# Rescheduling the next batch's group-norm statistics, normalisation and first projections across the last two head pairs of the attention stream

A Trainium2 kernel in raw Bass, reviewed for correctness before it was run.

## The reference

~~~python
import numpy as np
import jax
import jax.numpy as jnp
def _softmax(x, axis=-1):
    return jax.nn.softmax(x, axis=axis)
def _gelu(x):
    return jax.nn.gelu(x, approximate=True)
def _silu(x):
    return jax.nn.silu(x)
def _sigmoid(x):
    return jax.nn.sigmoid(x)
def _layernorm(x, axis=-1, eps=1e-5):
    m = jnp.mean(x, axis=axis, keepdims=True)
    v = jnp.var(x, axis=axis, keepdims=True)
    return (x - m) / jnp.sqrt(v + eps)
def _scatter_add(tgt, idx, src, axis=0):
    return tgt.at[idx].add(src)
def _segment_sum(src, seg, n):
    return jax.ops.segment_sum(src, seg, n)
kernel_name = 'mk_conv_seq_d1_conv_nchw512_e7a863'
def setup_inputs(seed: int = 0):
    np.random.seed(seed)
    _w = jnp.asarray
    def _rec_inputs():
        import jax
        import jax.numpy as jnp
        _gk = jax.random.key(seed)
        x = -0.0001732 + 1 * jax.random.normal(jax.random.fold_in(_gk, 1), (4, 512, 48, 48), jnp.float32)
        return x
    x = _rec_inputs()
    def _L0_conv_setup():
        import jax, jax.numpy as jnp
        import numpy as np
        import math
        C = 512
        N_HEADS = 8
        N_GROUPS = 32
        EPS = 1e-05
        key = jax.random.key(seed)
        k1, k2, k3 = jax.random.split(key, 3)
        B, H, W = (4, 48, 48)
        x = jax.random.normal(k1, (B, C, H, W), dtype=jnp.float32)
        gn_w = jnp.ones((C,), jnp.float32)
        gn_b = jnp.zeros((C,), jnp.float32)
        qkv_w = jax.random.normal(k2, (3 * C, C), jnp.float32) * (1.0 / math.sqrt(C))
        qkv_b = jnp.zeros((3 * C,), jnp.float32)
        proj_w = jax.random.normal(k3, (C, C), jnp.float32) * (1.0 / math.sqrt(C))
        proj_b = jnp.zeros((C,), jnp.float32)
        return {'x': x, 'gn_w': gn_w, 'gn_b': gn_b, 'qkv_w': qkv_w, 'qkv_b': qkv_b, 'proj_w': proj_w, 'proj_b': proj_b}
    _L0_conv_all = _L0_conv_setup()
    _L0_conv_in = {k: v for k, v in _L0_conv_all.items() if k in ('gn_w', 'gn_b', 'qkv_w', 'qkv_b', 'proj_w', 'proj_b', )}
    del _L0_conv_all
    return {
        "x": x,
        "L0_conv_gn_w": _L0_conv_in["gn_w"],
        "L0_conv_gn_b": _L0_conv_in["gn_b"],
        "L0_conv_qkv_w": _L0_conv_in["qkv_w"],
        "L0_conv_qkv_b": _L0_conv_in["qkv_b"],
        "L0_conv_proj_w": _L0_conv_in["proj_w"],
        "L0_conv_proj_b": _L0_conv_in["proj_b"],
    }
def reference(x, L0_conv_gn_w, L0_conv_gn_b, L0_conv_qkv_w, L0_conv_qkv_b, L0_conv_proj_w, L0_conv_proj_b):
    import jax
    import jax.numpy as jnp
    def _L0_conv_ref(x, gn_w, gn_b, qkv_w, qkv_b, proj_w, proj_b):
        import jax, jax.numpy as jnp
        import numpy as np
        import math
        C = 512
        N_HEADS = 8
        N_GROUPS = 32
        EPS = 1e-05
        b, c, h, w = x.shape
        T = h * w
        xf = x.reshape(b, c, T)
        xg = xf.reshape(b, N_GROUPS, c // N_GROUPS, T)
        mean = xg.mean(axis=(2, 3), keepdims=True)
        var = xg.var(axis=(2, 3), keepdims=True)
        xn = (xg - mean) * jax.lax.rsqrt(var + EPS)
        xn = xn.reshape(b, c, T) * gn_w[None, :, None] + gn_b[None, :, None]
        qkv = jnp.einsum('oc,bct->bot', qkv_w, xn) + qkv_b[None, :, None]
        ch = c // N_HEADS
        qkv = qkv.reshape(b * N_HEADS, 3 * ch, T)
        q, k, v = jnp.split(qkv, 3, axis=1)
        scale = 1.0 / math.sqrt(math.sqrt(ch))
        weight = jnp.einsum('bct,bcs->bts', q * scale, k * scale)
        weight = jax.nn.softmax(weight.astype(jnp.float32), axis=-1).astype(qkv.dtype)
        a = jnp.einsum('bts,bcs->bct', weight, v).reshape(b, c, T)
        hout = jnp.einsum('oc,bct->bot', proj_w, a) + proj_b[None, :, None]
        return (xn + hout).reshape(b, c, h, w)
    def _gn(v, G=32, eps=1e-5):
        B_, C_, H_, W_ = v.shape
        g = v.reshape(B_, G, C_ // G, H_, W_)
        m = jnp.mean(g, axis=(2, 3, 4), keepdims=True)
        s = jnp.var(g, axis=(2, 3, 4), keepdims=True)
        return ((g - m) / jnp.sqrt(s + eps)).reshape(v.shape)
    def _ln_c(v, eps=1e-6):
        m = jnp.mean(v, axis=1, keepdims=True)
        s = jnp.var(v, axis=1, keepdims=True)
        return (v - m) / jnp.sqrt(s + eps)
    def _ln_t(v, eps=1e-5):
        m = jnp.mean(v, axis=-1, keepdims=True)
        s = jnp.var(v, axis=-1, keepdims=True)
        return (v - m) / jnp.sqrt(s + eps)
    def _to_tokens(v):
        B_, C_, H_, W_ = v.shape
        return v.reshape(B_, C_, H_ * W_).transpose(0, 2, 1)
    def _from_tokens(t, like):
        B_, C_, H_, W_ = like.shape
        return t.transpose(0, 2, 1).reshape(B_, C_, H_, W_)
    x = _L0_conv_ref(x, L0_conv_gn_w, L0_conv_gn_b, L0_conv_qkv_w, L0_conv_qkv_b, L0_conv_proj_w, L0_conv_proj_b)
    return x
_drawn_inputs = setup_inputs
def setup_inputs(seed=0):
    import zlib
    import numpy as np
    out = dict(_drawn_inputs(seed))
    spreads = {'L0_conv_gn_w': (1.0, 0.2),
     'L0_conv_gn_b': (0.0, 0.1),
     'L0_conv_qkv_b': (0.0, 0.1),
     'L0_conv_proj_b': (0.0, 0.1)}
    factors = {}
    for name, (base, spread) in spreads.items():
        noise = np.random.default_rng([zlib.crc32(name.encode()), seed]).standard_normal(out[name].shape)
        drawn = base * np.exp(spread * noise) if base else spread * noise
        out[name] = jnp.asarray(drawn.astype(out[name].dtype))
    for name, factor in factors.items():
        out[name] = (out[name] * factor).astype(out[name].dtype)
    return out
~~~

## The kernel before

This version passed the check below.

Parts that the change does not touch are left out, as marked.

~~~python
import concourse.bass as bass
from concourse import mybir
from contextlib import ExitStack
def attention_block_program(nc, x, gn_w, gn_b, wqkv_t, bqk, bv, wproj_t, bproj, att, out):
    fp32 = mybir.dt.float32
    fp32r = mybir.dt.float32r
    ALU = mybir.AluOpType
    ACT = mybir.ActivationFunctionType
    AX = mybir.AxisListType
    B, C, T = x.shape
    H = 8
    D = C // H
    CT = C // 128
    GROUP = C // 32
    EPS = 1e-5
    SCALE = float(D) ** -0.5
    PAIRS = H // 2
    N = 384
    CH = T // N
    QT = N // 128
    KT = T // 128
    STEPS = KT * CH
    BSTEPS = PAIRS * STEPS
    GS = 2
    SLOTS = STEPS // GS
    BLOCKS = PAIRS * CH
    BLOCK_SLOTS = KT // GS
    ADDS = KT - 1
    VG = KT // 3
    RING = 8
    PRIMED = 1
    PJ = CH * CT
    XPARTS = 3
    XW = T // XPARTS
    XITEMS = CT * XPARTS
    PIECES = 4
    FIN_AFTER = 2
    AHEAD = KT + 6
    UNIT_KEYS = (256, 512)
    EARLY_Q = 2
    PROBS_PRIMED = AHEAD + 1
    INNER, LAST = range(2)
    PARTS = 4
    SPREAD = (((0, 0, 2), (1, 2, 4)), ((3, 0, 1), (4, 1, 2), (5, 2, 4)), ((6, 0, 1), (7, 1, 2), (8, 2, 4)))
    LAST_OWN_Q = (0, 1, 3, 4)
    LAST_NEXT_K = (24, 25, 27, 28, 31, 32)
    LAST_NEXT_Q = (33, 34)
    LAST_NEXT_V = (35, 36, 37, 39, 40, 41)
    STATS_AT, STATS_EVERY = 1, 2
    MEAN_SLOT, VAR_SLOT, COEF_SLOT = 13, 15, 18
    NORM_AT, NORM_EVERY = 39, 2
    COEF_AT = (PAIRS - 1) * (T // 128) * (T // N) // GS + COEF_SLOT
    SPLIT_AT = 43
    def kind_of(p):
        return LAST if p == PAIRS - 1 else INNER
    def batch_plan(more_batches):
        before, after = ([[] for _ in range(PAIRS * SLOTS)] for _ in range(2))
        def whole(at, s, key):
            at[s].append((key, 0, PARTS))
        for p in range(PAIRS):
            s0, kind = p * SLOTS, kind_of(p)
            own_q = [("q", p, c) for c in range(EARLY_Q, CH)]
            next_k = [("k", p + 1, c) for c in range(CH)]
            next_q = [("q", p + 1, c) for c in range(EARLY_Q)]
            next_v = [("v", p + 1, g) for g in range(VG)]
            if kind == INNER:
                for n, key in enumerate(own_q + next_k + next_q + next_v):
                    for s, a, b in SPREAD[n % 3]:
                        before[s0 + n // 3 * BLOCK_SLOTS + s].append((key, a, b))
            else:
                chunks = list(zip(own_q, LAST_OWN_Q))
                if more_batches:
                    chunks += [*zip(next_k, LAST_NEXT_K), *zip(next_q, LAST_NEXT_Q), *zip(next_v, LAST_NEXT_V)]
                    whole(before, s0 + MEAN_SLOT, ("groupmean", p + 1, 0))
                    whole(before, s0 + VAR_SLOT, ("groupvar", p + 1, 0))
                for key, s in chunks:
                    whole(before, s0 + s, key)
            for j in range(CH):
                if (p, j) != (PAIRS - 1, CH - 1):
                    whole(after, s0 + BLOCK_SLOTS * (j + 1) + FIN_AFTER, ("finish", p, j))
        return before, after
    def completed(items):
        return [key for key, _, b in items if b == PARTS]
    PLANS = [batch_plan(True), batch_plan(False)]
    TAIL = ("finish", PAIRS - 1, CH - 1)
    def stream_uses(plan):
        before, after = plan
        keys = [k for i in range(PAIRS * SLOTS) for k in completed(before[i] + after[i])] + [TAIL]
        return {k: n for n, k in enumerate(keys)}
    USES = [stream_uses(plan) for plan in PLANS]
    def prep_numbers(keys):
        return {k: n for n, k in enumerate(k for k in keys if k[0] in "qk")}
    PREPS = [prep_numbers(uses) for uses in USES]
    FIRST_BANKS = 5
    def first_order():
        order = [("groupmean", 0, 0), ("groupvar", 0, 0), ("bias", 0, 0), ("k", 0, 0), ("q", 0, 0)]
        for kc in range(CH):
            if kc + 1 < CH:
                order.append(("k", 0, kc + 1))
            order.append(("aux", 0, kc))
            order.append(("v", 0, kc))
            order += [("aux", qt, kc) for qt in range(1, QT)]
        for c in range(1, EARLY_Q):
            order.append(("q", 0, c))
        return order + [("aux", u // CH, u % CH) for u in range(QT * CH, AHEAD)]
    FIRST = first_order()
    FIRST_USES = {k: (n % FIRST_BANKS, n // FIRST_BANKS)
                  for n, k in enumerate(k for k in FIRST if k[0] != "aux")}
    FIRST_PREPS = prep_numbers(FIRST_USES)
    FIRST_UNITS = [k for k in FIRST if k[0] == "aux"]
    def first_count(bank):
        return sum(1 for k, _ in FIRST_USES.values() if k == bank)
    def use(b, last, key):
        return 0, first_count(0) + len(USES[0]) * b + USES[last][key]
    def prep_number(b, last, key):
        return len(FIRST_PREPS) + len(PREPS[0]) * b + PREPS[last][key]
    def unit_at(s, last):
        u = s + AHEAD
        if last and u >= BSTEPS:
            return None
        return u // STEPS, u % STEPS // CH, u % CH
    neg_rows = nc.dram_tensor("neg_rows", (2 * QT, 128), fp32, kind="Internal").ap()
    def ends_block(unit):
        _, qt, kc = unit
        return kc == CH - 1 and qt % QT == QT - 1
    def block_of(unit):
        p, qt, _ = unit
        return p * CH + qt // QT
    with ExitStack() as ctx:
        def sb(name, shape, dt=fp32):
            return ctx.enter_context(nc.sbuf_tensor(name, shape, dt))
        def sem(name):
            return ctx.enter_context(nc.semaphore(name))
        q_hi = sb("q_hi", [128, T], fp32r)
        q_lo = sb("q_lo", [128, T], fp32r)
        k_hi = [sb(f"k_hi{i}", [128, T], fp32r) for i in range(2)]
        k_lo = [sb(f"k_lo{i}", [128, T], fp32r) for i in range(2)]
        seeds = [sb(f"seeds{i}", [128, 2 * N]) for i in range(2)]
        xn = sb("xn", [128, CT, T])
        xtile = sb("xtile", [128, XPARTS, XW])
        vals = [sb(f"vals{i}", [128, KT, 128]) for i in range(2)]
        probs = sb("probs", [128, RING * 2 * N])
        denom = sb("denom", [128, 2, 2 * N])
        o_raw = sb("o_raw", [128, N])
        turned = sb("turned", [128, N])
        recip_cols = sb("recip_cols", [128, N // 32])
        recip = sb("recip", [128, N])
        o_norm = sb("o_norm", [128, N])
        wq = sb("wq", [128, CT, 128])
        wk = sb("wk", [128, CT, 128])
        wv = sb("wv", [128, CT, 128])
        wproj_hi = sb("wproj_hi", [128, CT, C], fp32r)
        wproj_lo = sb("wproj_lo", [128, CT, C], fp32r)
        att_hi0 = sb("att_hi0", [128, CT, N], fp32r)
        att_lo0 = sb("att_lo0", [128, CT, N], fp32r)
        att_raw1 = sb("att_raw1", [128, CT, N])
        groups = sb("groups", [128, 128])
        ones = sb("ones", [128, D])
        maxima = sb("maxima", [128, 2, KT, CH])
        neg_max = sb("neg_max", [128, 32])
        neg_cols = sb("neg_cols", [128, 32])
        bias_q = sb("bias_q", [128, H])
        bias_k = sb("bias_k", [128, H])
        spare = sb("spare", [128, 1])
        warm = sb("warm", [128, 1])
        small = sb("small", [128, 64])
        stats = sb("stats", [128, CH, 6])
        meanvar = sb("meanvar", [128, CT, 2])
        def cols(n):
            return small[:, CT * n:CT * (n + 1)]
        gw, gb, pb, bvs = cols(0), cols(1), cols(2), cols(3)
        next_a, next_b, res_a, res_b = cols(4), cols(5), cols(6), cols(7)
        dev, gmean, tmp, gvar, root, inv = cols(8), cols(9), cols(10), cols(11), cols(12), cols(13)
        def chunk(c):
            return slice(c * N, (c + 1) * N)
        def unit_keys(kc):
            start = kc // 2 * sum(UNIT_KEYS) + kc % 2 * UNIT_KEYS[0]
            return slice(start, start + UNIT_KEYS[kc % 2])
        def head(e):
            return slice(e * D, (e + 1) * D)
        def pair_bias(bias, p):
            return bias[:, p % PAIRS * 2:p % PAIRS * 2 + 1]
        def prob(s):
            return probs[:, s % RING * 2 * N:(s % RING + 1) * 2 * N]
        proj_sb = probs[:, 0:2 * CT * N].rearrange("p (o n) -> p o n", n=N)
        def xres(i):
            return probs[:, CT * N * (2 + i):CT * N * (3 + i)].rearrange("p (o n) -> p o n", n=N)
        def four(buf):
            return buf[:, 0:CT * N].rearrange("p (k n) -> p k n", n=N)
        last_keys = (PAIRS - 1) % 2
        att_raw = [four(xtile[:, :, :].rearrange("p a b -> p (a b)")), att_raw1[:, :, :]]
        att_hi = [att_hi0[:, :, :], four(k_hi[last_keys])]
        att_lo = [att_lo0[:, :, :], four(k_lo[last_keys])]
        wproj_full = xtile[:, :, :].rearrange("p a b -> p (a b)")[:, 0:CT * C].rearrange("p (k n) -> p k n", n=C)
        scores = ctx.enter_context(nc.psum_tensor("scores", [128, 2, 2, 512], fp32))
        oacc = ctx.enter_context(nc.psum_tensor("oacc", [128, 512], fp32))
        aux_banks = ctx.enter_context(nc.psum_tensor("aux_banks", [128, 2, 512], fp32))
        pool_bank = ctx.enter_context(nc.psum_tensor("pool_bank", [128, 512], fp32))
        def bank(u):
            k = u[0]
            return pool_bank[:, :] if k == 0 else scores[:, (k - 1) // 2, (k - 1) % 2, :]
        consts_in = sem("consts_in")
        wproj_in = sem("wproj_in")
        wproj_hi_ready = sem("wproj_hi_ready")
        wproj_lo_ready = sem("wproj_lo_ready")
        wq_in = sem("wq_in")
        wk_in = sem("wk_in")
        wv_in = sem("wv_in")
        x_in = [sem(f"x_in{i}") for i in range(XPARTS)]
        x0_in = [sem(f"x0_in{i}") for i in range(CT)]
        consts_made = sem("consts_made")
        masks_filled = sem("masks_filled")
        stats_taken = sem("stats_taken")
        stats_done = sem("stats_done")
        dev_ready = sem("dev_ready")
        root_ready = sem("root_ready")
        coefs_ready = sem("coefs_ready")
        shift_ready = sem("shift_ready")
        res_coefs_ready = sem("res_coefs_ready")
        chain = sem("chain")
        xn_ready = sem("xn_ready")
        bank_full = [sem(f"bank_full{i}") for i in range(FIRST_BANKS)]
        bank_free = [sem(f"bank_free{i}") for i in range(FIRST_BANKS)]
        hi_ready = sem("hi_ready")
        aux_full = sem("aux_full")
        aux_done = sem("aux_done")
        negated = sem("negated")
        neg_ready = sem("neg_ready")
        neg_out = sem("neg_out")
        seeds_in = [sem(f"seeds_in{i}") for i in range(2)]
        banks_opened = sem("banks_opened")
        seeded = sem("seeded")
        scores_full = sem("scores_full")
        probs_ready = sem("probs_ready")
        pv_done = sem("pv_done")
        added = sem("added")
        o_saved = sem("o_saved")
        cols_ready = sem("cols_ready")
        recip_ready = sem("recip_ready")
        o_normed = sem("o_normed")
        att_out = sem("att_out")
        att_back = [sem(f"att_back{i}") for i in range(2)]
        att_hi_ready = sem("att_hi_ready")
        att_lo_ready = sem("att_lo_ready")
        xres_in = [sem(f"xres_in{i}") for i in range(2)]
        proj_full = sem("proj_full")
        proj_saved = sem("proj_saved")
        out_ready = sem("out_ready")
        stored = [sem(f"stored{i}") for i in range(2)]
        block = ctx.enter_context(nc.Block())
        def first_batch(k):
            return k == 0
        def wait_full(engine, u):
            engine.wait_ge(bank_full[u[0]], u[1] + 1)
        def wait_free(engine, u):
            engine.wait_ge(bank_free[u[0]], u[1] + 1)
        def units_done(b, s):
            return AHEAD + BSTEPS * b + s + 1
        def fin_steps(j):
            t = GS * (BLOCK_SLOTS * (j + 1) + FIN_AFTER) + GS
            return [t + i for i in range(PIECES)]
        def pieces_at():
            at = {}
            for p in range(PAIRS):
                for j in range(CH):
                    if (p, j) != (PAIRS - 1, CH - 1):
                        for i, t in enumerate(fin_steps(j)):
                            at.setdefault(p * STEPS + t, []).append((p * CH + j, i))
            return at
        PIECES_AT = pieces_at()
        def put_at():
            return {p * STEPS + fin_steps(j)[-1]: p * CH + j for p in range(PAIRS) for j in range(CH)
                    if (p, j) != (PAIRS - 1, CH - 1)}
        PUT_AT = put_at()
        LAST_S0 = (PAIRS - 1) * STEPS
        STATS_STEPS = {LAST_S0 + STATS_AT + STATS_EVERY * n: n for n in range(XITEMS)}
        NORM_STEPS = {LAST_S0 + NORM_AT + NORM_EVERY * n: n for n in range(XITEMS)}
        @block.sync
        def _(sp):
            def load_weights(dst, p, col, signal):
                for i in range(2):
                    src = wqkv_t.rearrange("(k c) h n -> c k h n", c=128)[:, :, bass.ds(2 * p + i, 1), col:col + D]
                    sp.dma_start(dst[:, :, head(i)], src.rearrange("c k h n -> c k (h n)")).then_inc(signal, 16)
            def load_x(b, m):
                if m < XITEMS:
                    i, part = m // XPARTS, m % XPARTS
                else:
                    part, i = (m - XITEMS) // CT, (m - XITEMS) % CT
                buf = m % XPARTS
                sp.dma_start(xtile[:, buf, :], x[bass.ds(b, 1), i * 128:(i + 1) * 128, part * XW:(part + 1) * XW]
                             .rearrange("b c t -> (b c) t")).then_inc(x_in[buf], 16)
            def send_max(n, blk):
                par = blk % 2
                sp.wait_ge(neg_ready, n + 1)
                for i in range(4):
                    sp.dma_start(neg_rows[:, 32 * i:32 * (i + 1)],
                                 neg_cols[32 * i:32 * i + 2 * QT, :]).then_inc(neg_out, 16)
                sp.wait_ge(neg_out, 64 * (n + 1))
                if n >= 2:
                    sp.wait_ge(seeded, PRIMED + KT * (n - 1))
                sp.dma_start(seeds[par][:, :], neg_rows.rearrange("r q -> (r q)").partition_broadcast(128))\
                  .then_inc(seeds_in[par], 16)
            def put_block(b, blk):
                p, j = blk // CH, blk % CH
                sp.wait_ge(o_normed, PRIMED + BLOCKS * b + blk + 1)
                sp.dma_start(att[p, :, chunk(j)], o_norm[:, :]).then_inc(att_out, 16)
            def stream(b, last):
                before, _ = PLANS[last]
                nb = b + 1
                for s in range(BSTEPS):
                    p, t = s // STEPS, s % STEPS
                    kind = kind_of(p)
                    if s == LAST_S0 and not last:
                        sp.wait_ge(xn_ready, XITEMS * (b + 1))
                        for m in range(XPARTS):
                            load_x(nb, m)
                    if s in STATS_STEPS and not last:
                        n = STATS_STEPS[s]
                        sp.wait_ge(stats_taken, XITEMS * (b + 1) + n + 1)
                        load_x(nb, n + XPARTS)
                    if s in NORM_STEPS and not last and NORM_STEPS[s] + XPARTS < XITEMS:
                        n = NORM_STEPS[s]
                        sp.wait_ge(xn_ready, XITEMS * (b + 1) + n + 1)
                        load_x(nb, XITEMS + n + XPARTS)
                    unit = unit_at(s, last)
                    if unit is not None and ends_block(unit):
                        blk = block_of(unit)
                        send_max(BLOCKS * b + blk, blk)
                    if s in PUT_AT:
                        blk = PUT_AT[s]
                        put_block(b, blk)
                        if blk == BLOCKS - 4:
                            sp.wait_ge(xn_ready, XITEMS * (b + 1 if last else b + 2))
                            sp.wait_ge(att_out, PRIMED + 16 * (BLOCKS * b + blk + 1))
                            load_att(b, 0)
                            load_att(b, 1)
                        elif blk == BLOCKS - 2:
                            sp.wait_ge(att_out, PRIMED + 16 * (BLOCKS * b + blk + 1))
                            load_next_att(b, 0)
                    if s % GS < GS - 1:
                        continue
                    for key in completed(before[s // GS]):
                        if key == ("q", p, CH - 1) and not (last and p == PAIRS - 1):
                            wait_full(sp, use(b, last, key))
                            load_weights(wq, (p + 1) % PAIRS, 0, wq_in)
                        elif key == ("k", p + 1, CH - 1) and not (last and p >= PAIRS - 2):
                            wait_full(sp, use(b, last, key))
                            load_weights(wk, (p + 2) % PAIRS, D, wk_in)
                        elif key == ("v", p + 1, VG - 1) and not (last and p >= PAIRS - 2):
                            wait_full(sp, use(b, last, key))
                            load_weights(wv, (p + 2) % PAIRS, 2 * D, wv_in)
            def load_att(b, tc):
                i = tc % 2
                sp.dma_start(att_raw[i], att[:, :, chunk(tc)].rearrange("k c t -> c k t")).then_inc(att_back[i], 16)
            def load_next_att(b, tc):
                sp.wait_ge(att_lo_ready, CT * (CH * b + tc + 1))
                load_att(b, tc + 2)
            def chan(ap, b, tc):
                return ap[bass.ds(b, 1), :, chunk(tc)].rearrange("b (k c) t -> c (b k) t", c=128)
            def projection(b):
                sp.wait_ge(pv_done, PRIMED + BSTEPS * (b + 1))
                sp.wait_ge(added, PRIMED + ADDS * BLOCKS * (b + 1))
                for tc in range(2):
                    sp.dma_start(xres(tc), chan(x, b, tc)).then_inc(xres_in[tc], 16)
                for tc in range(CH):
                    i = tc % 2
                    if tc == 2:
                        sp.wait_ge(att_out, PRIMED + 16 * BLOCKS * (b + 1))
                    if tc + 3 < CH:
                        load_next_att(b, tc + 1)
                    if tc == 0:
                        put_block(b, BLOCKS - 1)
                    sp.wait_ge(out_ready, PRIMED + PJ * b + CT * (tc + 1))
                    sp.dma_start(chan(out, b, tc), xres(i)).then_inc(stored[i], 16)
                    if tc + 2 < CH:
                        sp.wait_ge(stored[i], PRIMED + 16 * (CH // 2 * b + tc // 2 + 1))
                        sp.dma_start(xres(i), chan(x, b, tc + 2)).then_inc(xres_in[i], 16)
            for s in (att_out, stored[0], stored[1]):
                sp.sem_inc(s, PRIMED)
            for i in range(CT):
                sp.dma_start(xn[:, i, :], x[0, i * 128:(i + 1) * 128, :]).then_inc(x0_in[i], 16)
            load_weights(wk, 0, D, wk_in)
            load_weights(wq, 0, 0, wq_in)
            for dst, src in ((gw, gn_w), (gb, gn_b), (pb, bproj), (bvs, bv)):
                sp.dma_start(dst, src).then_inc(consts_in, 16)
            for dst, r in ((bias_q, 0), (bias_k, D)):
                for e in range(2):
                    sp.dma_start(dst[head(e), 0:H - e], bqk[r:r + D, e:H]).then_inc(consts_in, 16)
            load_weights(wv, 0, 2 * D, wv_in)
            sp.dma_start(wproj_full, wproj_t.rearrange("(k c) n -> c k n", c=128)).then_inc(wproj_in, 16)
            wait_full(sp, FIRST_USES["k", 0, CH - 1])
            load_weights(wk, 1, D, wk_in)
            wait_full(sp, FIRST_USES["v", 0, VG - 1])
            load_weights(wv, 1, 2 * D, wv_in)
            send_max(0, 0)
            sp.wait_ge(wproj_lo_ready, 1)
            def batch(b, last):
                stream(b, last)
                projection(b)
            for b in range(B):
                batch(b, b == B - 1)
            for i in range(2):
                sp.wait_ge(stored[i], PRIMED + 16 * (CH // 2) * B)
            sp.wait_ge(att_out, PRIMED + 16 * BLOCKS * B)
            for par in range(2):
                sp.wait_ge(seeds_in[par], 16 * BLOCKS // 2 * B)
            for signal in (wq_in, wk_in, wv_in):
                sp.wait_ge(signal, 32 * PAIRS * B)
        @block.tensor
        def _(pe):
            mm = nc.tensor.matmul
            def bank_for(u):
                if u[1] > 0:
                    pe.wait_ge(bank_free[u[0]], u[1])
                return bank(u)
            def filled(ins, u):
                ins.then_inc(bank_full[u[0]], 1)
            def prep(w, c, u, since=0, until=PARTS):
                to = bank(u) if since else bank_for(u)
                for k in range(CT * since // PARTS, CT * until // PARTS):
                    for e in range(2):
                        last = mm(to[head(e), 0:N], w[:, k, head(e)], xn[:, k, chunk(c)],
                                  start=(k == 0), stop=(k == CT - 1))
# ... lines 424 to 472 left out
            def make_pv(s, b, last):
                p, t = s // STEPS, s % STEPS
                kt = t % KT
                if t == 0 and p > 0:
                    wait_free(pe, use(b, last, ("v", p, VG - 1)))
                pe.wait_ge(probs_ready, PROBS_PRIMED + BSTEPS * b + s + 1)
# ... lines 479 to 484 left out
            def unit_of_step(s, b, last):
# ... lines 486 to 488 left out
                p, qt, kc = unit
                if kc == 0 and qt % QT == 0:
                    if qt == 0:
                        wait_free(pe, use(b, last, ("k", p, CH - 1)))
                    wait_free(pe, use(b, last, ("q", p, qt // QT)))
                max_unit(AHEAD + BSTEPS * b + s, p, qt, kc)
            def behind(key, since, until, b, last):
# ... lines 496 to 502 left out
                elif kind == "k":
                    if since == 0:
                        pe.wait_ge(wk_in, 32 * (pairs + 1))
                    if p == PAIRS and i % 2 == 0:
                        pe.wait_ge(xn_ready, XITEMS * (b + 1) + CT * (i // 2 + 1))
                    prep(wk, i, u, since, until)
                elif kind == "v":
# ... lines 510 to 512 left out
                elif kind == "finish":
                    finish(b, p * CH + i, u)
                elif kind == "groupmean":
                    group_mean(b + 1, u)
                else:
                    group_var(b + 1, u)
            def stream(b, last):
                before, after = PLANS[last]
                pe.wait_ge(proj_saved, PRIMED + PJ * b)
                for i in range(PAIRS * SLOTS):
                    first, second = GS * i, GS * i + 1
                    unit_of_step(first, b, last)
                    make_scores(first, b)
                    make_scores(second, b)
                    unit_of_step(second, b, last)
                    for key, since, until in before[i]:
                        behind(key, since, until, b, last)
                    if i:
# ... lines 531 to 536 left out
            def projection(b, last):
                pe.wait_ge(wproj_lo_ready, 1)
                for tc in range(CH):
                    i = tc % 2
                    if tc == 1:
                        finish(b, BLOCKS - 1, use(b, last, TAIL))
                        if not last:
                            wait_free(pe, use(b, last, ("v", PAIRS, VG - 1)))
                    for low in range(2):
# ... lines 546 to 548 left out
                        for ot in range(CT):
                            n = tc * CT + ot
                            if not low and n >= 4:
                                pe.wait_ge(proj_saved, PRIMED + PJ * b + n - 3)
                            for w, a in products:
                                for k in range(CT):
                                    ins = mm(scores[:, n // 2 % 2, n % 2, 0:N], w[:, k, ot * 128:(ot + 1) * 128],
                                             a[:, k, :], start=(not low and w is wproj_hi and k == 0),
                                             stop=(low == 1 and k == CT - 1))
                            if low:
                                ins.then_inc(proj_full, 1)
# ... lines 560 to 562 left out
            for key in FIRST:
                kind, i, j = key
                u = FIRST_USES.get(key)
                if kind == "groupmean":
                    group_mean(0, u)
                elif kind == "groupvar":
                    group_var(0, u)
                elif kind == "bias":
# ... lines 571 to 586 left out
                else:
                    if j == 0 and i % QT == 0:
                        wait_free(pe, FIRST_USES["q", 0, i // QT])
                    if i == 0:
# ... lines 591 to 602 left out
        def _(act):
# ... lines 604 to 614 left out
            def normalize(n, k):
                part, i = n // CT, n % CT
                to = xn[:, i, part * XW:(part + 1) * XW]
                tile = to
                if not first_batch(k):
                    tile = xtile[:, n % XPARTS, :]
                    act.wait_ge(x_in[n % XPARTS], 16 * (2 * CT * (k - 1) + (XITEMS + n) // XPARTS + 1))
                act.wait_ge(coefs_ready, k + 1)
                a(to, tile, ACT.Identity, scale=next_a[:, i:i + 1], bias=next_b[:, i:i + 1]).then_inc(xn_ready, 1)
# ... lines 624 to 656 left out
            def behind(key, b, last):
# ... lines 658 to 663 left out
                elif kind == "v":
                    v_group(vals[p % 2], i, u)
                elif kind == "groupvar":
                    sqrt(u)
            def stream(b, last):
                before, after = PLANS[last]
                for i in range(PAIRS * SLOTS):
                    for s in range(GS * i, GS * i + GS):
                        exponentials(s, b)
                    for s in range(GS * i + 2, min(GS * i + 4, BSTEPS)):
                        seed(s, b)
                    for key in completed(before[i]):
                        behind(key, b, last)
                    if i and i % BLOCK_SLOTS == 0:
                        save_o(b, i // BLOCK_SLOTS - 1)
                    for key in completed(after[i]):
                        behind(key, b, last)
                    for s in range(GS * i, GS * i + GS):
                        if s in NORM_STEPS and not last:
                            if NORM_STEPS[s] == 0:
                                wait_full(act, use(b, last, ("q", PAIRS - 1, CH - 1)))
                            normalize(NORM_STEPS[s], b + 1)
                    n = i - (PAIRS - 1) * SLOTS - SPLIT_AT
                    if 0 <= n < CT:
                        att_high(b, 0, slice(n, n + 1))
                save_o(b, BLOCKS - 1)
            def projection(b, last):
                att_high(b, 1)
                act.wait_ge(res_coefs_ready, b + 1)
                for n in range(PJ):
# ... lines 694 to 698 left out
                    a(proj_sb[:, n % 8, :], scores[:, n // 2 % 2, n % 2, 0:N], ACT.Identity,
                      bias=res_b[:, n % CT:n % CT + 1]).then_inc(proj_saved, 1)
                    if n % CT == CT - 1 and n // CT + 2 < CH:
                        att_high(b, n // CT + 2)
                    if n == PJ - 3 and not last:
                        seed(0, b + 1, PRIMED + PJ * b + n + 1)
                    if n == PJ - 1 and not last:
                        seed(1, b + 1, PRIMED + PJ * b + n + 1)
            act.sem_inc(probs_ready, PROBS_PRIMED)
            for s in (o_saved, proj_saved, seeded):
                act.sem_inc(s, PRIMED)
            sqrt(FIRST_USES["groupvar", 0, 0])
            for n in range(XITEMS):
                normalize(n, 0)
            act.wait_ge(consts_in, 128)
# ... lines 714 to 734 left out
        def _(dve):
            v = nc.vector
            NORM_LINKS = 7
# ... lines 738 to 741 left out
            def unit_max(n, qt, kc, rows_negated):
                dve.wait_ge(aux_full, n + 1)
                if kc == 0 and qt % QT == 0 and rows_negated is not None:
                    dve.wait_ge(neg_ready, rows_negated)
                v.tensor_reduce(maxima[:, :, qt, kc], aux_banks[:, :, 0:UNIT_KEYS[kc % 2]], AX.X, ALU.max)\
# ... lines 747 to 758 left out
            def take_stats(n, k):
# ... lines 760 to 764 left out
                else:
                    tile = xtile[:, part, :]
                    dve.wait_ge(x_in[part], 16 * (2 * CT * (k - 1) + i + 1))
                if part == 0 and (i or not first_batch(k)):
                    dve.wait_ge(stats_done, CT * k + i)
                for c in range(2):
# ... lines 771 to 779 left out
            def deviations(k, u):
                at = NORM_LINKS * k
                wait_full(dve, u)
                if not first_batch(k):
                    dve.wait_ge(coefs_ready, k)
                v.tensor_tensor(dev, meanvar[:, :, 0], bank(u)[:, 0:CT], ALU.subtract)
# ... lines 786 to 792 left out
            def coefs(k):
# ... lines 794 to 800 left out
                link(v.tensor_tensor(inv, inv, tmp, ALU.mult), at + 5)
                if not first_batch(k):
                    dve.wait_ge(res_coefs_ready, k)
                v.tensor_tensor(next_a, inv, gw, ALU.mult).then_inc(chain, 1)
# ... lines 805 to 844 left out
            def behind(key, b, last):
# ... lines 846 to 849 left out
                elif kind == "k":
                    low_part(k_hi[p % 2], k_lo[p % 2], i, pair_bias(bias_k, p), u,
                             prep_number(b, last, key))
                elif kind == "groupmean":
                    deviations(b + 1, u)
                elif kind == "groupvar":
                    group_variance(u)
            def stream(b, last):
                before, _ = PLANS[last]
                for i in range(PAIRS * SLOTS + 1):
                    for s in range(GS * i, min(GS * i + GS, BSTEPS)):
                        unit_of_step(s, b, last)
                        if s % GS == 0 and i:
                            for key in completed(before[i - 1]):
                                behind(key, b, last)
                        for blk, piece in PIECES_AT.get(s, ()):
                            take_recip(b, blk, use(b, last, ("finish", blk // CH, blk % CH)), piece)
                        if s in STATS_STEPS and not last:
                            take_stats(STATS_STEPS[s], b + 1)
                    if i == PAIRS * SLOTS:
                        for key in completed(before[i - 1]):
                            behind(key, b, last)
                    if i == COEF_AT and not last:
                        coefs(b + 1)
                    n = i - (PAIRS - 1) * SLOTS - SPLIT_AT - 1
                    if 0 <= n < CT:
                        att_low(b, 0, slice(n, n + 1))
            def projection(b, last):
# ... lines 878 to 880 left out
                for n in range(PJ):
                    tc, ot = n // CT, n % CT
                    i = tc % 2
                    if ot == 0 and 0 < tc < CH - 1:
                        att_low(b, tc + 1)
                    if ot == 0:
# ... lines 887 to 894 left out
            v.memset(neg_max[:, :], 0.0).then_inc(consts_made, 1)
            for n in range(XITEMS):
                take_stats(n, 0)
            deviations(0, FIRST_USES["groupmean", 0, 0])
            group_variance(FIRST_USES["groupvar", 0, 0])
            dve.wait_ge(consts_in, 128)
            coefs(0)
# ... lines 902 to 963 left out
def kernel(**inputs):
# ... lines 965 to 969 left out
    B, C, HH, WW = x.shape
    H, CT = 8, C // 128
    D = C // H
# ... lines 973 to 987 left out
    aps = {n: nc.dram_tensor(n, v.shape, mybir.dt.from_np(v.dtype), kind="ExternalInput").ap()
           for n, v in arrays.items()}
    att = nc.dram_tensor("att", (CT, 128, HH * WW), fp32, kind="Internal").ap()
    out = nc.dram_tensor("out", (B, C, HH * WW), fp32, kind="ExternalOutput").ap()
# ... lines 992 to 995 left out
~~~

## The change

The change spreads the preparation of the next batch more evenly under the attention stream. Loading x, its statistics, the group mean and variance matmuls and the coefficients move from the last head pair into the one before it. Normalisation can then start at step 18 of the last pair. The last pair's own q chunks and the next batch's k, q and v projections are cut into small parts over consecutive slots, so that no single slot holds TensorE long.

~~~diff
--- before.py
+++ after.py
@@ -41,16 +41,16 @@
     PROBS_PRIMED = AHEAD + 1
     INNER, LAST = range(2)
     PARTS = 4
     SPREAD = (((0, 0, 2), (1, 2, 4)), ((3, 0, 1), (4, 1, 2), (5, 2, 4)), ((6, 0, 1), (7, 1, 2), (8, 2, 4)))
-    LAST_OWN_Q = (0, 1, 3, 4)
-    LAST_NEXT_K = (24, 25, 27, 28, 31, 32)
-    LAST_NEXT_Q = (33, 34)
-    LAST_NEXT_V = (35, 36, 37, 39, 40, 41)
-    STATS_AT, STATS_EVERY = 1, 2
-    MEAN_SLOT, VAR_SLOT, COEF_SLOT = 13, 15, 18
-    NORM_AT, NORM_EVERY = 39, 2
-    COEF_AT = (PAIRS - 1) * (T // 128) * (T // N) // GS + COEF_SLOT
+    LAST_OWN_Q = (((0, 0, 2), (1, 2, 4)), ((3, 0, 2), (4, 2, 4)), ((5, 0, 2), (6, 2, 4)), ((7, 0, 2), (8, 2, 4)))
+    LAST_RUNS = ((13, (1, 1, 2)), (16, (1, 1, 1, 1)),
+                 *((r + d, n) for r in (21, 30, 39) for d, n in ((0, (1, 1, 2)), (3, (1, 1, 2)), (6, (2, 2)))),
+                 *((r, (2, 2)) for r in (48, 50, 52)))
+    STATS_AT, STATS_EVERY = 44, 2
+    MEAN_SLOT, VAR_SLOT, COEF_SLOT = 38, 47, 49
+    NORM_AT, NORM_EVERY = 18, 2
+    COEF_AT = (PAIRS - 2) * SLOTS + COEF_SLOT
     SPLIT_AT = 43
     def kind_of(p):
         return LAST if p == PAIRS - 1 else INNER
     def batch_plan(more_batches):
@@ -67,15 +67,20 @@
                 for n, key in enumerate(own_q + next_k + next_q + next_v):
                     for s, a, b in SPREAD[n % 3]:
                         before[s0 + n // 3 * BLOCK_SLOTS + s].append((key, a, b))
             else:
-                chunks = list(zip(own_q, LAST_OWN_Q))
+                for key, parts in zip(own_q, LAST_OWN_Q):
+                    for s, a, b in parts:
+                        before[s0 + s].append((key, a, b))
                 if more_batches:
-                    chunks += [*zip(next_k, LAST_NEXT_K), *zip(next_q, LAST_NEXT_Q), *zip(next_v, LAST_NEXT_V)]
-                    whole(before, s0 + MEAN_SLOT, ("groupmean", p + 1, 0))
-                    whole(before, s0 + VAR_SLOT, ("groupvar", p + 1, 0))
-                for key, s in chunks:
-                    whole(before, s0 + s, key)
+                    for key, (s, parts) in zip(next_k + next_q + next_v, LAST_RUNS):
+                        done = 0
+                        for n in parts:
+                            before[s0 + s].append((key, done, done + n))
+                            s, done = s + 1, done + n
+            if p == PAIRS - 2 and more_batches:
+                whole(before, s0 + MEAN_SLOT, ("groupmean", PAIRS, 0))
+                whole(before, s0 + VAR_SLOT, ("groupvar", PAIRS, 0))
             for j in range(CH):
                 if (p, j) != (PAIRS - 1, CH - 1):
                     whole(after, s0 + BLOCK_SLOTS * (j + 1) + FIN_AFTER, ("finish", p, j))
         return before, after
@@ -272,9 +277,10 @@
             return {p * STEPS + fin_steps(j)[-1]: p * CH + j for p in range(PAIRS) for j in range(CH)
                     if (p, j) != (PAIRS - 1, CH - 1)}
         PUT_AT = put_at()
         LAST_S0 = (PAIRS - 1) * STEPS
-        STATS_STEPS = {LAST_S0 + STATS_AT + STATS_EVERY * n: n for n in range(XITEMS)}
+        STATS_S0 = (PAIRS - 2) * STEPS
+        STATS_STEPS = {STATS_S0 + STATS_AT + STATS_EVERY * n: n for n in range(XITEMS)}
         NORM_STEPS = {LAST_S0 + NORM_AT + NORM_EVERY * n: n for n in range(XITEMS)}
         @block.sync
         def _(sp):
             def load_weights(dst, p, col, signal):
@@ -309,9 +315,9 @@
                 nb = b + 1
                 for s in range(BSTEPS):
                     p, t = s // STEPS, s % STEPS
                     kind = kind_of(p)
-                    if s == LAST_S0 and not last:
+                    if s == STATS_S0 and not last:
                         sp.wait_ge(xn_ready, XITEMS * (b + 1))
                         for m in range(XPARTS):
                             load_x(nb, m)
                     if s in STATS_STEPS and not last:
~~~

## The check

The check is the build for the chip, then a run in the instruction-level simulator with its race detector on. The run must end, and the outputs must be finite and agree with the reference within bounds. The ways it can end:

A. it passes
B. a data race: two accesses to the same memory (SBUF, PSUM or DRAM) that nothing orders, a PSUM bank conflict among them
C. a semaphore race: a wait that different increments can meet, or an increment or clear that is not ordered with a wait and can change what the wait sees
D. deadlock or hang: instructions wait on each other for ever, whether the build finds the cycle, the simulator stops, or the run times out
E. NaN or inf turns up in an output or on the way
F. wrong values: finite, but they differ from the reference by more than the check allows
G. a read of memory that was never written or still holds another tile's data, or an access out of bounds
H. the build refuses the kernel: no space, an operand or instruction that the hardware rules do not allow, or a check of the builder such as low-precision accumulation
I. the chip stops the program with an error

## The review, before the run

Constants: KT=18, CH=6, STEPS=108, SLOTS=54, BLOCK_SLOTS=9, AHEAD=24, XITEMS=12. The new pieces start in pair 2, whose first slot is 108 and first step 216.

**Pool bank, the riskiest resource.** Every streamed key uses bank 0 (`use` returns `0, ...`). Each use must wait for the previous use's `bank_free`, as `bank_for` does. DVE takes a key of slot i-1 in its iteration i, and only after `unit_of_step(s, b, last)` for s=2i. That call waits for `aux_full`, which PE raises at the start of its own slot i. So a key in `before[i]` that DVE frees cannot be followed by another bank-0 use in the same slot i.

The old tables obey this:
- Finishes sit in `after` at local slots 2, 11, 20, 29, 38 and 47.
- SPREAD leaves slot 2 of each block empty.
- The old last-pair lists skip 2, 11, 20, 29 and 38, and never reach 47.
- The new LAST_OWN_Q and LAST_RUNS also skip all six.

`MEAN_SLOT, VAR_SLOT = 38, 47` do not. Pair 2 has `("finish", 2, 3)` in `after` at 9·4+2 = 38 and `("finish", 2, 4)` at 47.

Batch 0, global slot 146 (steps 292 and 293):
- PE issues the units of both steps. `aux_full` reaches 24+294 = 318.
- PE issues groupmean from `before[146]`, then the PV work, then finish (2,3) from `after[146]`. The finish is the very next use of bank 0, so it waits until groupmean's use is freed.
- Groupmean's reader is `deviations` on DVE. It is reached at i=147, s=294, after `unit_of_step(294)`, which waits `aux_full` ≥ 24+294+1 = 319.
- PE issues that unit only at the top of slot 147, behind the blocked finish.

PE waits for DVE and DVE waits for PE. ACT has no visible groupmean branch that could free the bank. Slot 47 repeats the pattern with groupvar.

This rests on three things in omitted lines: finish calling `bank_for(u)`, `after[i]` running inside slot i, and DVE's unit number matching PE's. The names, the `before[i] + after[i]` order in `stream_uses`, and `units_done` all support them. If finish did not wait, it would overwrite the bank under DVE's read instead.

**xtile.** Loads at STATS_S0 wait `xn_ready`. Later loads wait `stats_taken` n+1 or `xn_ready` n+1. Statistics end at local step 66 and load items up to m=14; normalisation loads the other nine. `load_att(b, 0)` still waits `XITEMS * (b + 2)`. Safe.

**xn.** The first normalise of the next batch waits for the full of `("q", PAIRS - 1, CH - 1)`. That key completes in slot 8, and normalise starts at step 18, slot 9. PE issues q in order, so all old readers are done. Safe.

**Next k chunks.** Chunk 0 starts at slot 13 and needs four normalised items, which ACT issues in slots 9 to 12. Chunk 2 starts at slot 21 and needs eight, issued by slot 16. Chunk 4 starts at slot 27 and needs twelve, issued by slot 20. Safe.

**Parts.** Every run sums to 4. There are 14 runs for 6+2+6 keys. Runs do not overlap, the last ends at slot 53, and no finish falls inside one. Use numbering follows issue order.

**Coefficients.** `coefs` at pair 2 slot 49 comes after groupvar at 47. `next_a` was read by the previous normalise, ordered through `xn_ready`, SP and `x_in`. The `res_coefs_ready` wait is kept; its producer is in omitted code, a smaller doubt.

**Shapes, dtypes, numerics.** Unchanged; only the order of work moves.

Least trust: `MEAN_SLOT` at 38, in the same slot as a finish. A slot free of finishes would need room in `before`, or the finish would have to move one slot later.

A 6%, B 3%, C 1%, D 87%, E 0.5%, F 1%, G 0.5%, H 0.5%, I 0.5%.
Forecast: D.

## The result

The version deadlocked.

~~~text
DeadlockException: Deadlock detected!
simulate(): machine quiescent with 42 timeline(s) still parked — deadlock:
  core 0 I-298: parked on SemWait { wait: SyncWait { sync_type: semaphore, id: 152, ant_name: Some("o_normed"), wait_mode: sem_ge_imm, wait_value: Some(17), wait_reg: None }, receive_overhead_ns: 0 }
  core 0 I-32339: parked on SemWait { wait: SyncWait { sync_type: semaphore, id: 145, ant_name: Some("scores_full"), wait_mode: sem_ge_imm, wait_value: Some(295), wait_reg: None }, receive_overhead_ns: 8 }
  core 0 I-32342: parked on DeviceAcquire { device: Engine { engine: Activation, component: WAIT_STAGE }, role: OTHER, parts: DeviceParts { mask: 65535, mode: 0 } }
  core 0 I-43395: parked on SemWait { wait: SyncWait { sync_type: semaphore, id: 136, ant_name: Some("aux_full"), wait_mode: sem_ge_imm, wait_value: Some(319), wait_reg: None }, receive_overhead_ns: 7 }
  core 0 I-43397: parked on DeviceAcquire { device: Engine { engine: DVE, component: WAIT_STAGE }, role: OTHER, parts: DeviceParts { mask: 65535, mode: 0 } }
  core 0 I-49369: parked on SemWait { wait: SyncWait { sync_type: semaphore, id: 146, ant_name: Some("probs_ready"), wait_mode: sem_ge_imm, wait_value: Some(320), wait_reg: None }, receive_overhead_ns: 8 }
  core 0 I-6445: parked on DeviceAcquire { device: Engine { engine: PE, component: WAIT_STAGE }, role: OTHER, parts: DeviceParts { mask: 65535, mode: 0 } }
  core 0 I-6445: parked on SemWait { wait: SyncWait { sync_type: semaphore, id: 130, ant_name: Some("bank_free0"), wait_mode: sem_ge_imm, wait_value: Some(69), wait_reg: None }, receive_overhead_ns: 29 }
  core 0 I-6446: parked on DeviceAcquire { device: Engine { engine: PE, component: WAIT_STAGE }, role: OTHER, parts: DeviceParts { mask: 65535, mode: 0 } }
  core 0 I-6448: parked on DeviceAcquire { device: Engine { engine: PE, component: WAIT_STAGE }, role: OTHER, parts: DeviceParts { mask: 65535, mode: 0 } }
  core 0 I-6449: parked on DeviceAcquire { device: Engine { engine: PE, component: WAIT_STAGE }, role: OTHER, parts: DeviceParts { mask: 65535, mode: 0 } }
  core 0 I-6451: parked on DeviceAcquire { device: Engine { engine: PE, component: WAIT_STAGE }, role: OTHER, parts: DeviceParts { mask: 65535, mode: 0 } }
  core 0 I-6452: parked on DeviceAcquire { device: Engine { engine: PE, component: WAIT_STAGE }, role: OTHER, parts: DeviceParts { mask: 65535, mode: 0 } }
  core 0 I-6453: parked on DeviceAcquire { device: Engine { engine: PE, component: WAIT_STAGE }, role: OTHER, parts: DeviceParts { mask: 65535, mode: 0 } }
[cut]
~~~

## The repair

A later version passed the same check. Against the failing version:

~~~diff
--- before.py
+++ after.py
@@ -854,33 +854,39 @@
                 if kind == "q":
                     low_part(q_hi, q_lo, i, pair_bias(bias_q, p), u, prep_number(b, last, key))
                 elif kind == "k":
                     low_part(k_hi[p % 2], k_lo[p % 2], i, pair_bias(bias_k, p), u,
                              prep_number(b, last, key))
                 elif kind == "groupmean":
                     deviations(b + 1, u)
                 elif kind == "groupvar":
                     group_variance(u)
+            def low_parts(items):
+                return [key for key in completed(items) if key[0] in "qk"]
             def stream(b, last):
                 before, _ = PLANS[last]
                 for i in range(PAIRS * SLOTS + 1):
                     for s in range(GS * i, min(GS * i + GS, BSTEPS)):
                         unit_of_step(s, b, last)
                         if s % GS == 0 and i:
-                            for key in completed(before[i - 1]):
+                            for key in low_parts(before[i - 1]):
                                 behind(key, b, last)
                         for blk, piece in PIECES_AT.get(s, ()):
                             take_recip(b, blk, use(b, last, ("finish", blk // CH, blk % CH)), piece)
                         if s in STATS_STEPS and not last:
                             take_stats(STATS_STEPS[s], b + 1)
                     if i == PAIRS * SLOTS:
-                        for key in completed(before[i - 1]):
+                        for key in low_parts(before[i - 1]):
                             behind(key, b, last)
+                    else:
+                        for key in completed(before[i]):
+                            if key[0] not in "qk":
+                                behind(key, b, last)
                     if i == COEF_AT and not last:
                         coefs(b + 1)
                     n = i - (PAIRS - 1) * SLOTS - SPLIT_AT - 1
                     if 0 <= n < CT:
                         att_low(b, 0, slice(n, n + 1))
             def projection(b, last):
                 att_low(b, 1)
                 for piece in range(PIECES):
                     take_recip(b, BLOCKS - 1, use(b, last, TAIL), piece)
~~~

## Which parts matter

Each of these was run through the same check:

- only the part of the repair at lines 863 to 863 (from `def stream(b, last):`) of the failing version: deadlocked, as before
- the repair without its part at lines 869 to 869 (from `for key in completed(before[i - 1]):`) of the failing version: failed with a data race ("RaceCondition: Single-core race (core 0) / READ(small) without proper synchronization with prior op WRITE(small) which is DVE instruction #545, but this READ is only synchronized with DVE instructions through #542. / Prior Instruction I-43406 : DVE TensorTensor wait:S[coefs_ready]>=1 out=[dt.float32@small_set+32:[[64, 128], [1, 4]]] in=[dt.float32@meanvar_set:[[8, 128], [2, 4]], dt.float32@pool_bank_set:[[512, 128], [1, 4]]] op=AluOpType.subtract ")
- the repair without its part at lines 876 to 878 (from `for key in completed(before[i - 1]):`) of the failing version: deadlocked, as before

## Why

The fault is `MEAN_SLOT` in `MEAN_SLOT, VAR_SLOT = 38, 47`, which puts groupmean in `before` of pair `PAIRS - 2` in the slot of a finish, together with the late slot in which DVE serves it. All streamed keys share bank 0, because `use` returns `0, ...`.

Pair 2 starts at slot 2·54 = 108, so groupmean sits in `before[146]`. The finish of block (2, 3) sits in `after` at 108 + 9·4 + 2 = 146, the same slot.

In code order, PE's slot 146 (steps 292 and 293) issues the units of both steps, then groupmean, then finish (2, 3). Only in slot 147 does it issue the unit of step 294. DVE's iteration 146 takes the units of steps 292 and 293. Its iteration 147 first takes the unit of step 294, and only then runs `for key in completed(before[i - 1]):`, which calls `deviations`.

So PE stands at the finish, waiting for groupmean's bank to be freed. DVE holds that release, but it comes after a wait for a unit that PE issues behind the finish.

The numbers in the message agree:

- **PE, `bank_free0` ≥ 69.** `FIRST_USES` puts numbers 0, 5, 10 and 15 on bank 0, four uses. Before finish (2, 3) the plan holds 36 keys of pairs 0 and 1, 13 of pair 2, 15 finishes and groupmean, 65 in all. 4 + 65 = 69, so the waiter is that finish and the missing release is groupmean's.
- **DVE, `aux_full` ≥ 319.** 24 + 294 + 1, the unit of step 294.
- **SP, `o_normed` ≥ 17.** 1 + 15 + 1, block 15, which is (2, 3).

ACT's `scores_full` and the `probs_ready` wait of 320 (25 + 294 + 1) fit step 294 and follow from PE standing still.

The repair serves keys that are not q or k at the end of their own slot, through the new `else:` branch. `deviations` then runs after the units of steps 292 and 293. PE has issued both of these ahead of groupmean, so nothing DVE waits for lies behind the finish. This removes the cycle; it does not merely quiet the check. `take_recip` for block 15 starts at step 294, so it still comes later.

The runs of parts sort the lines:

- **The helper `low_parts` alone** deadlocked. A definition that nothing calls changes nothing.
- **Without lines 876 to 878** the early service is gone and the filtered first loop drops the group keys. DVE never frees the bank, and the run deadlocked.
- **Without line 869** each group key is served twice, in iterations i and i + 1. The run then raced. The write named is `deviations` for the next batch: `small` offset 32 is `cols(8)`, that is `dev`, under `coefs_ready` ≥ 1. So line 869 keeps the early service from being repeated.

The tail loop's change to `low_parts` looks inert. The last slot completes at most a v key, for which DVE's `behind` has no visible branch. This was not run separately.

The other new tables (`LAST_OWN_Q`, `LAST_RUNS`, `STATS_AT`, `NORM_AT`) have no part in this cycle: the first two place keys only in the last pair, in slots without a finish, and the other two place none. All the new tables, `MEAN_SLOT` among them, stay in the passing version.

The evidence does not settle whether groupvar at 47, which shares its slot with finish (2, 4), would have stopped the failing version too, since the first cycle came before it. Nor does it say which instruction did the racing read.

## On a chip

The chip would hang as well: PE and DVE each wait for a semaphore value that needs a later instruction of the other. This rests on the code's order and on the Trainium skill: "TensorE: Matmul & The Clock Gate" says matmuls stay in program order and VectorE's queue is strict FIFO, and "Debugging Trainium Hangs" lists unsatisfiable semaphore waits as a cause of hangs. Not run on a chip.

## The review in hindsight

The review was right, in both the place and the mechanism. The deciding step was to place DVE's service of a key one slot after PE's use of it: "DVE takes a key of slot i-1 in its iteration i, and only after `unit_of_step(s, b, last)` for s=2i." From this it drew a rule: a bank-0 use that DVE frees cannot be followed by another bank-0 use in the same slot. It then checked the old and new tables against the finish slots 2, 11, 20, 29, 38 and 47. Its count of `aux_full` ≥ 319 is the value the simulator printed.

It named what it could not see, chiefly that the finish waits through `bank_for(u)`. The printed wait `bank_free0` ≥ 69 confirms it.

One remark does not hold up: that "the finish would have to move one slot later". `SPREAD` opens a run on bank 0 at slot 3 of each block and closes it at slot 5, so a finish in `after` of slot 3 would land inside an open run and take a lower use number than that run. In pair 2 every slot other than slot 2 of a block belongs to such a run. The repair that passed moved DVE's service instead. This alternative was not run.

## What to carry to other kernels

When a schedule table moves work on a shared bank, list every use of that bank slot by slot, in the order the producer issues them, with the point at which each consumer frees it. If the consumer frees a use one slot late, behind a wait on the producer's next slot, a second use in the same slot closes a cycle. When such a service is moved earlier, take it out of its old place as well: here, leaving both gave a data race, and removing it without replacement gave the deadlock again.
